# Conditioned wave-kernel attention block followed by a top-two mixture of experts

A Trainium2 kernel in raw Bass, and a series of changes to it. Each change is traced through the code, then its result is given.

Sixteen images are handled as nine units, `NU`, of one or two images, and each of the five engines runs its own unrolled queue in which the stages of neighbouring units overlap. The Vector engine builds attention rows in `AT`, the Tensor engine transposes them through `four_banks` and attends into `pY`, and the Scalar engine evacuates PSUM. For the experts, Tensor puts the mask rows in `pL`, Scalar copies them to `mkT`, and SP writes them to DRAM and reads them back broadcast into `mkb`; units `LATE` and `LAST` broadcast through the Tensor engine instead. `masked` multiplies the masks by `h2T` into `hm[b]`, `back_experts` accumulates in `pE` or `pY`, and `back_moe`, `back_out` and `total` add the result to `x`. All order between engines comes from counting semaphores, and most thresholds are computed from the unit and image numbers.

## The inputs

The reference program's inputs, by name, type and shape:

~~~text
L0_attn_x: float32 [16, 256, 128]
L0_attn_wave_w: float32 [16, 128]
L0_attn_wave_b: float32 [16]
L0_attn_kernel_w: float32 [512, 128]
L0_attn_kernel_b: float32 [512]
L0_attn_out_w: float32 [128, 128]
L0_ffn_router_w: float32 [8, 128]
L0_ffn_router_b: float32 [8]
L0_ffn_expert_w: float32 [8, 128, 128]
L0_ffn_expert_b: float32 [8, 128]
L0_c: float32 [16, 128]
L0_wmod: float32 [128, 768]
~~~

## The kernel

This version passes the check below. Parts that the changes do not touch are left out, as marked.

~~~python
from contextlib import ExitStack
import numpy as np
import concourse.bass as bass
from concourse import mybir
ALU = mybir.AluOpType
ACT = mybir.ActivationFunctionType
AX = mybir.AxisListType
F32 = mybir.dt.float32
BF16 = mybir.dt.bfloat16
I16 = mybir.dt.int16
P = 128
B, L, C = 16, 256, 128
LT = L // P
H, D = 8, 16
S, HALF = 33, 16
E = 8
EM = E - 1
EPS = 1e-5
NP = 3
NW = H * S
HG = 3
NG = -(-H // HG)
UNITS = ((0, 1),) + tuple((i, 2) for i in range(1, B - 1, 2)) + ((B - 1, 1),)
NU = len(UNITS)
BT = 2 * LT
BLK = 6
NB = -(-L // BLK)
SHIFT = 28
STAGES = ((5, 0, 9), (4, 12, 45), (3, 4, 50), (2, 0, 46), (1, 0, 44), (0, 0, 43))
NGRID = 50
WIDE = 64
ROWS = H + 1
RW = ROWS * S
MW = NB * BLK
OVER = MW - L
AW = MW + OVER
END, FAR = 19, 10
FREQ_MID, FREQ_T = 8.5, 7.5
PHASE = 16.0
ROUND = 12582912.0
def constants():
# ... lines 42 to 51 left out
    c["ends"] = np.broadcast_to(np.tile(ends, BT).reshape(1, -1), (P, BT * 2 * END)).astype(np.float32)
    p = np.arange(P, dtype=np.float32)
    c["lcol"] = np.stack([P + p if bt % LT else L - 1 - p for bt in range(BT)], axis=1)
    c["erow"] = np.broadcast_to(np.tile(np.arange(E, dtype=np.float32), NP), (P, NP * E)).copy()
# ... lines 56 to 59 left out
PACKS = {
# ... lines 61 to 68 left out
def build(nc, t):
    ctx = ExitStack()
    with ctx:
        def sb(name, shape, dt=F32):
            return ctx.enter_context(nc.sbuf_tensor(name, shape, dt))
        def bank(name):
            return ctx.enter_context(nc.psum_tensor(name, [P, 512], F32))
        def sem(name):
            return ctx.enter_context(nc.semaphore(name))
        packs, at = {}, {}
        for pack, (rows, columns) in PACKS.items():
            if pack in ("proj", "bias"):
                continue
            packs[pack] = sb(pack, [rows, sum(n for _, n in columns)])
            c0 = 0
            for name, n in columns:
                at[name] = packs[pack][:, c0:c0 + n]
                c0 += n
        ident, xrow, off, lcol, erow = (at[n] for n in ("ident", "xrow", "off", "lcol", "erow"))
        ends = at["ends"].rearrange("p (a s) -> p a s", s=2 * END)
# ... lines 89 to 98 left out
        ebt = sb("ebt", [NP * E, 2, C], BF16); ebp = sb("ebp", [NP * E, C], BF16)
        sel = sb("sel", [NP * E, EM, P], BF16)
        warm = sb("warm", [P, 512], BF16)
        cT = sb("cT", [P, B]); scT = sb("scT", [P, B])
# ... lines 103 to 113 left out
        T = [sb(f"T{i}", [P, BT, ROWS, WIDE]) for i in range(2)]
# ... lines 115 to 123 left out
        AT = sb("AT", [P, BT, H, AW])
        A = [sb(f"A{i}", [P, LT, H, L]) for i in range(2)]
# ... lines 126 to 131 left out
        h2T = sb("h2T", [P, BT * P]); h2L = sb("h2L", [P, L])
        lg = sb("lg", [P, BT, E]); top = sb("top", [P, BT, E]); topi = sb("topi", [P, BT, E], mybir.dt.uint32)
        hit = sb("hit", [P, BT, 2, NP * E], BF16); ident16 = sb("ident16", [P, P], BF16);
        mkT = sb("mkT", [NP * E, BT * P], BF16); mkL = sb("mkL", [NP * E, L], BF16)
        mkb = [sb(f"mkb{i}", [P, EM, BT * P], BF16) for i in range(2)]
        hm = [sb(f"hm{i}", [P, EM, L]) for i in range(2)]
        moeT = sb("moeT", [P, BT * P])
        scratch = nc.dram_tensor("mask_rows", (2, EM, BT * P), BF16, kind="Internal").ap()
        pT = [bank("pT0"), bank("pT1")]
        pR = [bank("pR0"), bank("pR1")]
        pX = bank("pX")
        pY = bank("pY")
        pE = bank("pE")
        pL = bank("pL")
        d_c = sem("d_c"); d_wmod = [sem(f"d_wmod{i}") for i in range(2)]; d_first = sem("d_first"); d_early = sem("d_early"); d_late = sem("d_late"); d_kb = sem("d_kb")
        d_proj = sem("d_proj"); d_bits = sem("d_bits"); d_exp = sem("d_exp")
        d_x = [sem(f"d_x{i}") for i in range(NU)]
        d_mk = sem("d_mk"); d_mkb = [sem(f"d_mkb{i}") for i in range(2)]
        d_out = sem("d_out")
        g_zero = sem("g_zero"); a_zero = sem("a_zero"); a_id = sem("a_id"); v_zero = sem("v_zero")
        v_kbp = sem("v_kbp"); v_ebp = sem("v_ebp"); v_modT = sem("v_modT"); v_gate = sem("v_gate")
        a_silc = sem("a_silc"); t_mod = sem("t_mod")
        v_bs1 = sem("v_bs1"); v_mv1 = sem("v_mv1"); v_ve1 = sem("v_ve1")
        a_sum1 = sem("a_sum1"); a_mu1 = sem("a_mu1"); a_sq1 = sem("a_sq1"); g_ve1 = sem("g_ve1"); g_rs1 = sem("g_rs1"); a_xn1 = sem("a_xn1")
        v_bs2 = sem("v_bs2"); v_mv2 = sem("v_mv2"); v_ve2 = sem("v_ve2")
        a_mu2 = sem("a_mu2"); a_sq2 = sem("a_sq2"); g_ve2 = sem("g_ve2"); g_rs2 = sem("g_rs2"); a_xn2 = sem("a_xn2")
        v_we = sem("v_we"); g_nm1 = sem("g_nm1"); g_nm2 = sem("g_nm2")
        t_xT = sem("t_xT"); a_hT = sem("a_hT"); t_hb = sem("t_hb"); a_hs = sem("a_hs")
        t_row = sem("t_row"); a_row = sem("a_row"); a_th = sem("a_th")
        v_sum = sem("v_sum"); v_f = sem("v_f"); v_fp = sem("v_fp"); v_inv = sem("v_inv"); v_lin = sem("v_lin"); a_u = sem("a_u"); a_uR = sem("a_uR")
        v_eI = sem("v_eI"); v_sc = sem("v_sc"); v_sf = sem("v_sf"); v_near = sem("v_near")
        v_mask = sem("v_mask"); v_lpe = sem("v_lpe"); v_fe = sem("v_fe"); v_pe = sem("v_pe"); v_kap = sem("v_kap")
        a_abs = sem("a_abs"); a_c = sem("a_c"); v_prod = sem("v_prod")
        v_net = sem("v_net"); v_mult = sem("v_mult"); v_end = sem("v_end"); v_endw = sem("v_endw")
        t_A = sem("t_A"); a_A = sem("a_A"); t_ao = sem("t_ao"); a_ao = sem("a_ao"); t_y = sem("t_y"); a_y = sem("a_y")
        a_g = sem("a_g"); t_g = sem("t_g"); v_x2 = sem("v_x2")
        t_x2T = sem("t_x2T"); a_h2T = sem("a_h2T"); t_lg = sem("t_lg"); v_lg = sem("v_lg")
        v_top = sem("v_top"); v_topi = sem("v_topi"); v_hit = sem("v_hit");
        t_mk = sem("t_mk"); a_mk = sem("a_mk"); t_mb = sem("t_mb"); v_hm = sem("v_hm")
        t_moe = sem("t_moe"); a_moe = sem("a_moe"); t_out = sem("t_out"); v_out = sem("v_out")
        block = ctx.enter_context(nc.Block())
        N_ZERO = 5
        LAST = NU - 1
        LATE = NU - 2
        EARLY = 2
        def spread(ap, shape, axis):
            return ap.unsqueeze(axis).to_broadcast(shape)
        def run(i, lag, stage, *args):
            if 0 <= i + lag < NU:
                stage(i + lag, *args)
# ... lines 182 to 184 left out
        def before(n):
            return UNITS[n][0] if n < NU else B
        def tiles(n):
            return LT * UNITS[n][1]
        def of_x(n):
            return x[:, LT * before(n):LT * before(n) + tiles(n), :]
        def rows_of(name, n):
            i0, ni = UNITS[n]
            return t[name][i0:i0 + ni].rearrange("b (t p) c -> p (b t) c", p=P)
        def moe_bank(n):
            return pY if n == LATE else pE
        def h2T_of(n):
            return h2L if n == LAST else h2T
        def mkT_of(n):
            return mkL if n == LAST else mkT
        def four_banks(k):
            return (pT[0], pT[1], pR[0], pR[1])[k % 4]
        def late_image(n, b):
            return before(n) + b - before(LATE)
        def masked_before(img):
            return img + 3 * max(img - before(LATE), 0)
        def scale_of(k, n, b):
            return modT[:, k, before(n) + b:before(n) + b + 1]
# ... lines 208 to 211 left out
        def cells_of(bt):
            return AT[:, bt, :, MW - 1::-1] if bt % LT == 0 else AT[:, bt, :, OVER:AW]
        @block.sync
        def _(sp):
            def load_x(n):
                sp.dma_start(of_x(n), rows_of("x", n)).then_inc(d_x[n], 16)
            load_x(0)
            sp.dma_start(packs["first"][:, :], t["first"]).then_inc(d_first, 16)
            sp.dma_start(proj[:, 0:NW + H], t["proj"][:, 0:NW + H]).then_inc(d_proj, 16)
            sp.dma_start(proj[:, NW + H:NW + 2 * H], t["proj"][:, NW + 32:NW + 40]).then_inc(d_proj, 16)
            load_x(1)
            sp.dma_start(packs["early"][:, :], t["early"]).then_inc(d_early, 16)
            sp.dma_start(bits[:, :, :], t["bits"].rearrange("p (k j) -> p k j", j=NGRID)).then_inc(d_bits, 16)
            sp.dma_start(packs["experts"][:, :], t["experts"]).then_inc(d_exp, 16)
            sp.wait_ge(a_hT, 1)
            load_x(2)
            sp.dma_start(packs["late"][:, :], t["late"]).then_inc(d_late, 16)
            sp.dma_start(rb[:, :], t["rb"].rearrange("(a e) -> a e", a=1).to_broadcast([P, E])).then_inc(d_late, 16)
            for n in range(3, NU):
                load_x(n)
            def masks(n):
                if n >= LATE:
                    return
                w = tiles(n) * P
                sp.wait_ge(a_mk, n + 1)
                if n >= 2:
                    sp.wait_ge(d_mkb[n % 2], 16 * (n // 2))
                sp.dma_start(scratch[n % 2][:, 0:w], mkT[0:EM, 0:w]).then_inc(d_mk, 16)
                sp.wait_ge(d_mk, 16 * (n + 1))
                if n >= 2:
                    sp.wait_ge(v_hm, before(n - 1))
                sp.dma_start(mkb[n % 2][:, :, 0:w], spread(scratch[n % 2][:, 0:w], [P, EM, w], 0)).then_inc(d_mkb[n % 2], 16)
            def store(n):
                sp.wait_ge(v_out, n + 1)
                sp.dma_start(rows_of("out", n), of_x(n)).then_inc(d_out, 16)
            for i in range(-2, NU + 2):
                run(i, -1, masks)
                run(i, -2, store)
            sp.wait_ge(d_out, 16 * NU)
        @block.gpsimd
        def _(pool):
            nc.gpsimd.memset(mhalf[:, :], -0.5).then_inc(g_zero, 1)
            nc.gpsimd.memset(proj[:, NW + 2 * H:RW], 0.0).then_inc(g_zero, 1)
            nc.gpsimd.memset(kbl[:, NW + 2 * H:RW], 0.0).then_inc(g_zero, 1)
            for i in range(2):
                nc.gpsimd.memset(hs[i][:, :, :, :], 0.0).then_inc(g_zero, 1)
            pool.wait_ge(g_zero, 1)
            def variance(w, sq, ve, done, count):
                nc.gpsimd.tensor_scalar(ve[:, 0:w], sq[:, 0:w], 1.0 / C, EPS, ALU.mult, ALU.add).then_inc(done, 1)
                pool.wait_ge(done, count)
# ... lines 262 to 266 left out
            def rstd1(n):
                if n > 0:
                    pool.wait_ge(a_xn1, n)
                if n < EARLY:
                    pool.wait_ge(v_ve1, n + 1)
                else:
                    pool.wait_ge(a_sq1, n - EARLY + 1)
                    variance(tiles(n), sq1, ve1, g_ve1, n - EARLY + 1)
                rstd(n, ve1, rs1, g_rs1, mu1, nm1, g_nm1)
            def rstd2(n):
                if n > 0:
                    pool.wait_ge(a_xn2, n)
                if n < LATE:
                    pool.wait_ge(a_sq2, n + 1)
                    variance(tiles(n), sq2, ve2, g_ve2, n + 1)
                else:
                    pool.wait_ge(v_ve2, n - LATE + 1)
                rstd(n, ve2, rs2, g_rs2, mu2, nm2, g_nm2)
            for i in range(-2, NU + 2):
                run(i, -1, rstd2)
                run(i, 2, rstd1)
        @block.scalar
        def _(act):
# ... lines 290 to 295 left out
            act.dma_start(wmod[:, 2 * C:6 * C], t["wmod"][:, 2 * C:6 * C]).then_inc(d_wmod[1], 16)
            def squares(n, junk, total, mu, meant, count, sq, done):
                w = tiles(n)
                nc.scalar.activation(mu[:, 0:w], total[:, 0:w], ACT.Copy, scale=-1.0 / C).then_inc(meant, 1)
                act.wait_ge(meant, count)
                for bt in range(w):
# ... lines 302 to 318 left out
            def stats2(n):
                act.wait_ge(v_x2, n + 1)
                if n > 0:
                    act.wait_ge(t_x2T, n)
                    act.wait_ge(g_nm2, n)
                squares(n, xn2, sum2, mu2, a_mu2, n + 1, sq2, a_sq2)
            def clear(bt):
                nc.scalar.activation(T[1][:, bt, :, :], spread(warm[:, 0:WIDE], [P, ROWS, WIDE], 1), ACT.Copy).then_inc(a_zero, 1)
            def normal(n, ready, xn, rs, nm, done):
                act.wait_ge(ready, n + 1)
# ... lines 329 to 337 left out
            def norm2(n):
                if n >= LATE:
                    act.wait_ge(t_x2T, n)
                normal(n, g_nm2, xn2, rs2, nm2, a_xn2)
# ... lines 342 to 404 left out
            def front_fall(n):
                w = tiles(n)
                act.wait_ge(a_abs, BLK * (n + 1))
                nc.scalar.activation(c[:, 0:w, :], c[:, 0:w, :], ACT.Relu, bias=1.0, scale=-1.0).then_inc(a_c, 1)
            def mid_A(n, b, halves=(0, 1)):
                img = before(n) + b
                if n > 0:
                    act.wait_ge(t_ao, before(n - 1) + min(b, UNITS[n - 1][1] - 1) + 1)
                for m in halves:
                    for j in range(H // 2):
                        k = 4 * m + j
                        act.wait_ge(t_A, 8 * img + k + 1)
                        nc.scalar.activation(A[b][:, m, 2 * j:2 * j + 2, :].rearrange("p h l -> p (h l)"), four_banks(k)[:, :],
                                             ACT.Copy).then_inc(a_A, 1)
            def mid_ao(n):
                w = tiles(n) * P
                act.wait_ge(t_ao, before(n + 1))
                if n > 0:
                    act.wait_ge(t_y, n)
                nc.scalar.activation(aoT[:, 0:w], pY[:, 0:w], ACT.Copy).then_inc(a_ao, 1)
            def mid_y(n):
                w = tiles(n) * P
                act.wait_ge(t_y, n + 1)
                if n > 0:
                    act.wait_ge(t_g, n)
                nc.scalar.activation(y[:, 0:w], pY[:, 0:w], ACT.Silu).then_inc(a_y, 1)
            def mid_gate(n):
                if n == 0:
                    act.wait_ge(v_gate, 3)
                act.wait_ge(a_y, n + 1)
                for b in range(UNITS[n][1]):
                    nc.scalar.activation(y[:, b * L:(b + 1) * L], y[:, b * L:(b + 1) * L], ACT.Copy,
                                         scale=scale_of(2, n, b)).then_inc(a_g, 1)
            def back_h2T(n):
                act.wait_ge(t_x2T, n + 1)
                if n == 0:
                    act.wait_ge(v_modT, 4)
                if n > 0 and n != LAST:
                    act.wait_ge(v_hm, before(n))
                    act.wait_ge(t_lg, n)
                for b in range(UNITS[n][1]):
                    nc.scalar.activation(h2T_of(n)[:, b * L:(b + 1) * L], pX[:, b * L:(b + 1) * L], ACT.Identity,
                                         bias=scale_of(3, n, b), scale=scale_of(4, n, b)).then_inc(a_h2T, 1)
            def back_mk(n):
                w = tiles(n) * P
                act.wait_ge(t_mk, n + 1)
                if 0 < n < LAST:
                    act.wait_ge(t_moe, before(n))
                    act.wait_ge(d_mk, 16 * n)
                nc.scalar.activation(mkT_of(n)[:, 0:w], pL[0:NP * E, 0:w], ACT.Copy).then_inc(a_mk, 1)
            def back_moe(n):
                if n > 0:
                    act.wait_ge(t_out, n)
                act.wait_ge(t_moe, before(n + 1))
                for b in range(UNITS[n][1]):
                    nc.scalar.activation(moeT[:, b * L:(b + 1) * L], moe_bank(n)[:, b * L:(b + 1) * L], ACT.Copy,
                                         scale=scale_of(5, n, b)).then_inc(a_moe, 1)
            for i in range(-2, LAST):
                second(i, -1, mid_A, 1)
                run(i, 1, front_hT)
                if i == -1:
# ... lines 466 to 477 left out
                run(i, 1, front_row, 3)
                run(i, 1, front_wave)
                if i == -1:
                    clear(3)
                    act.wait_ge(d_first, 16)
                    nc.scalar.activation(ident16[:, :], ident, ACT.Copy).then_inc(a_id, 1)
                run(i, -1, stats2)
                run(i, 0, front_fall)
                if i >= 0:
                    run(i, 1, front_hs)
                run(i, -1, norm2)
                run(i, 2, sums1)
                run(i, -1, back_h2T)
                run(i, 1, front_u)
                if i < 0:
                    run(i, 1, front_hs)
                run(i, 2, squares1)
                run(i, -2, back_moe)
                run(i, 0, mid_A, 0)
                run(i, -1, back_mk)
                run(i, 2, norm1)
                if i == -2:
                    act.wait_ge(v_zero, 1)
                    clear(0)
            mid_A(LATE, 1)
            front_c(LAST, 0, BLK)
            mid_ao(LATE)
            front_fall(LAST)
            mid_y(LATE)
            mid_gate(LATE)
            mid_A(LAST, 0)
            norm2(LATE)
            mid_ao(LAST)
            back_h2T(LATE)
            mid_y(LAST)
            mid_gate(LAST)
            back_mk(LATE)
            back_moe(LATE - 1)
            norm2(LAST)
            back_h2T(LAST)
            back_mk(LAST)
            back_moe(LATE)
            back_moe(LAST)
        @block.vector
        def _(dve):
            def parts_of(x_, rest, parts, done):
                nc.vector.tensor_copy(parts[:, 0, :], x_).then_inc(done, 1)
                dve.wait_ge(done, 1)
                nc.vector.tensor_tensor(rest, x_, parts[:, 0, :], ALU.subtract).then_inc(done, 1)
                dve.wait_ge(done, 2)
                nc.vector.tensor_copy(parts[:, 1, :], rest).then_inc(done, 1)
                dve.wait_ge(done, 3)
                nc.vector.tensor_tensor(parts[:, 2, :], rest, parts[:, 1, :], ALU.subtract).then_inc(done, 1)
            def on_partitions(parts, sums_, out, of_part, done):
                dve.wait_ge(done, 4)
                nc.vector.tensor_scalar(sums_[:, 0, :], parts[:, 0, :], of_part[:, 0:1], None, ALU.mult).then_inc(done, 1)
                dve.wait_ge(done, 5)
                nc.vector.scalar_tensor_tensor(sums_[:, 1, :], parts[:, 1, :], of_part[:, 1:2], sums_[:, 0, :],
                                               ALU.mult, ALU.add).then_inc(done, 1)
                dve.wait_ge(done, 6)
                nc.vector.scalar_tensor_tensor(out, parts[:, 2, :], of_part[:, 2:3], sums_[:, 1, :],
                                               ALU.mult, ALU.add).then_inc(done, 1)
            def start():
# ... lines 541 to 554 left out
            def selectors():
                nc.vector.tensor_copy(sel[:, :, :], spread(ident[0:NP * E, 0:EM], [NP * E, EM, P], 2)).then_inc(v_ebp, 1)
            def expert_weights():
                dve.wait_ge(d_late, 32)
                nc.vector.tensor_tensor(weT[:, 0:EM, :], weT[:, 0:EM, :], spread(weT[:, EM, :], [P, EM, C], 1),
                                        ALU.subtract).then_inc(v_we, 1)
                dve.wait_ge(v_we, 1)
                nc.vector.tensor_scalar(weT[:, EM, :], weT[:, EM, :], 2.0, None, ALU.mult).then_inc(v_we, 1)
            def modulation(part):
                ks = slice(0, 2) if part == 0 else slice(2, 6)
                dve.wait_ge(t_mod, part + 1)
                nc.vector.tensor_copy(modT[:, ks, :].rearrange("p k b -> p (k b)"),
# ... lines 567 to 593 left out
            def stats2(n):
                w = tiles(n)
                dve.wait_ge(v_x2, n + 1)
                for bt in range(w):
                    ins = nc.vector.bn_stats(st2[:, bt, :], of_x(n)[:, bt, :])
                ins.then_inc(v_bs2, 1)
                dve.wait_ge(v_bs2, n - LATE + 1)
                for bt in range(w):
                    ins = nc.vector.bn_aggr(mv2[:, bt, :], st2[:, bt, :])
                ins.then_inc(v_mv2, 1)
                dve.wait_ge(v_mv2, n - LATE + 1)
                dve.wait_ge(g_nm2, n)
                nc.vector.tensor_scalar(mu2[:, 0:w], mv2[:, 0:w, 0], -1.0, None, ALU.mult)
                nc.vector.tensor_scalar(ve2[:, 0:w], mv2[:, 0:w, 1], EPS, None, ALU.add).then_inc(v_ve2, 1)
# ... lines 608 to 626 left out
            def both(n):
                return fe[:, 0:tiles(n), :].rearrange("p a (e s) -> p a e s", e=2)
            def past_ends(n):
# ... lines 630 to 632 left out
                nc.vector.tensor_tensor(both(n), both(n),
                                        spread(lpe[:, 0:w, :], [P, w, 2, END], 3), ALU.add).then_inc(v_pe, 1)
            def ends_of(n):
                dve.wait_ge(v_pe, n + 1)
# ... lines 637 to 645 left out
            def stage_masks(n):
# ... lines 647 to 651 left out
                nc.vector.tensor_tensor(mask[:, :, 0:w, :], spread(eI[:, 0:w, :], [P, nk, w, NGRID], 1),
                                        spread(bits[:, :, :], [P, nk, w, NGRID], 2), ALU.bitwise_and).then_inc(v_mask, 1)
            def offset(n):
                w = tiles(n)
# ... lines 656 to 658 left out
            def cells_from(n):
# ... lines 660 to 663 left out
                nc.vector.tensor_tensor(near[:, 0:w, :], sf[:, 0:w, :], spread(f[:, 0:w], [P, w, NB], 2),
                                        ALU.mult).then_inc(v_near, 1)
            def network(n, stages):
                for k in stages:
                    bit, j0, j1 = STAGES[k]
                    if k == 0:
                        dve.wait_ge(v_mask, n + 1)
                        dve.wait_ge(v_prod, 2 * (n + 1))
                    else:
                        dve.wait_ge(v_net, len(STAGES) * n + k)
                    w = tiles(n)
                    rows = T[n % 2][:, 0:w, 0:H, :]
                    nc.vector.copy_predicated(rows[:, :, :, j0:j1],
                                              spread(mask[:, k, 0:w, j0:j1], [P, w, H, j1 - j0], 2),
                                              rows[:, :, :, j0 + (1 << bit):j1 + (1 << bit)]).then_inc(v_net, 1)
            def product(n, far):
# ... lines 680 to 682 left out
                w = tiles(n)
                prod, side, c0, count = ((prodN, 1, SHIFT + S - END, END), (prodF, 0, SHIFT, FAR))[far]
                nc.vector.tensor_tensor(prod[:, 0:w, :, :], T[n % 2][:, 0:w, 0:H, c0:c0 + count],
                                        spread(kap[:, 0:w, side, 0:count], [P, w, H, count], 2), ALU.mult).then_inc(v_prod, 1)
            def sum_ends(n, far):
                w = tiles(n)
                dve.wait_ge(v_prod, 2 * (n + 1))
                if n > 0:
                    dve.wait_ge(v_end, before(n))
                cells = endw[:, 0:w, :, :].rearrange("p (b t) e h -> p b (t e) h", t=LT)
                own, prod = ((slice(0, 4, 3), prodN), (slice(1, 3), prodF))[far]
                src = prod[:, 0:w, :, :].rearrange("p (b t) h s -> p b t h s", t=LT)
                nc.vector.tensor_reduce(cells[:, :, own, :], src, AX.X, ALU.add).then_inc(v_endw, 1)
            def spread_out(n, bt):
                b = bt // LT
                if bt == 0:
                    dve.wait_ge(v_net, len(STAGES) * (n + 1))
                    dve.wait_ge(a_c, n + 1)
                if n > 0 and bt % LT == 0:
                    dve.wait_ge(t_A, 8 * (before(n - 1) + min(b, UNITS[n - 1][1] - 1) + 1))
                nc.vector.tensor_tensor(
                    cells_of(bt).rearrange("p h (j r) -> p h j r", r=BLK),
                    spread(T[n % 2][:, bt, 0:H, 0:NB], [P, H, NB, BLK], 3),
                    spread(c[:, bt, :].rearrange("p (j r) -> p j r", r=BLK), [P, H, NB, BLK], 1),
                    ALU.mult).then_inc(v_mult, 1)
            def set_ends(n, b):
                dve.wait_ge(v_mult, LT * (before(n) + b + 1))
                dve.wait_ge(v_endw, 2 * (n + 1))
                nc.vector.tensor_copy(AT[:, 2 * b:2 * b + 2, :, OVER:AW:L - 1],
                                      endw[:, 2 * b:2 * b + 2, :, :].rearrange("p t e h -> p t h e")).then_inc(v_end, 1)
            def residual(n):
                dve.wait_ge(t_g, n + 1)
                if n > 0:
                    dve.wait_ge(a_mu2, min(n, LATE))
                for bt in range(tiles(n)):
                    ins = nc.vector.scalar_tensor_tensor(of_x(n)[:, bt, :], pY[:, bt * C:(bt + 1) * C], 1.0, of_x(n)[:, bt, :],
                                                         ALU.mult, ALU.add, accum_out=sum2[:, bt:bt + 1])
                ins.then_inc(v_x2, 1)
            def route(n):
                logits(n)
                best(n)
                hits(n)
            def logits(n):
# ... lines 726 to 729 left out
                nc.vector.tensor_tensor(lg[:, 0:w, :], pL[:, 0:w * E].rearrange("p (a e) -> p a e", e=E),
                                        spread(rb[:, :], [P, w, E], 1), ALU.add).then_inc(v_lg, 1)
            def best(n):
                dve.wait_ge(v_lg, n + 1)
# ... lines 734 to 738 left out
            def hits(n):
                w = tiles(n)
                dve.wait_ge(v_topi, LT * before(n + 1))
                if n > 0:
                    dve.wait_ge(t_mk, n)
                nc.vector.tensor_tensor(hit[:, 0:w, :, :], spread(spread(erow, [P, 2, NP * E], 1), [P, w, 2, NP * E], 1),
                                        spread(topi[:, 0:w, 0:2], [P, w, 2, NP * E], 3), ALU.is_equal).then_inc(v_hit, 1)
            def masked(n, b, quarters=range(4)):
                dve.wait_ge(a_h2T, before(n) + b + 1)
                if n > 0:
                    dve.wait_ge(t_moe, before(n - 1) + min(b, UNITS[n - 1][1] - 1) + 1)
                own = h2T_of(n)[:, b * L:(b + 1) * L]
                if n >= LATE:
                    for k in quarters:
                        dve.wait_ge(t_mb, 4 * late_image(n, b) + k + 1)
                        ne = min(2, EM - 2 * k)
                        nc.vector.tensor_tensor(hm[b][:, 2 * k:2 * k + ne, :],
                                                four_banks(k)[:, 0:ne * L].rearrange("p (e l) -> p e l", e=ne),
                                                spread(own, [P, ne, L], 1), ALU.mult).then_inc(v_hm, 1)
                    return
                if b == 0:
                    dve.wait_ge(d_mkb[n % 2], 16 * (n // 2 + 1))
                nc.vector.tensor_tensor(hm[b][:, :, :], mkb[n % 2][:, :, b * L:(b + 1) * L],
                                        spread(own, [P, EM, L], 1), ALU.mult).then_inc(v_hm, 1)
            def total(n):
                dve.wait_ge(t_out, n + 1)
                nc.vector.tensor_tensor(of_x(n), moe_bank(n)[:, 0:tiles(n) * C].rearrange("p (a c) -> p a c", c=C),
                                        of_x(n),
                                        ALU.add).then_inc(v_out, 1)
            start()
            stats1(0)
            projection_parts()
            modulation(0)
            projection_rows()
            for i in range(-1, LAST):
                run(i, 0, network, range(0, 1))
                if i == -1:
                    stats1(1)
                    expert_parts()
                run(i, 0, sum_ends, 0)
                run(i, 0, network, range(1, 2))
                run(i, 0, sum_ends, 1)
                run(i, 0, network, range(2, 4))
                run(i, -2, masked, 0)
                run(i, 0, network, range(4, 5))
                run(i, -1, residual)
                second(i, -2, masked, 1)
                run(i, 0, network, range(5, 6))
                if i == 0:
                    selectors()
                elif i == 1:
                    expert_weights()
                run(i, 1, line)
# ... lines 792 to 799 left out
                run(i, 1, moves)
                run(i, -1, logits)
                run(i, 1, stage_masks)
                run(i, -1, best)
                run(i, 1, offset)
                run(i, -1, hits)
                second(i, 0, spread_out, 2)
                second(i, 0, spread_out, 3)
                run(i, 1, cells_from)
                second(i, 0, set_ends, 1)
                run(i, -2, total)
                if i == 0:
                    modulation(1)
                    gates()
            network(LAST, range(0, 1))
            sum_ends(LAST, 0)
            network(LAST, range(1, 2))
            sum_ends(LAST, 1)
            network(LAST, range(2, 6))
            masked(LATE - 1, 0)
            spread_out(LAST, 0)
            spread_out(LAST, 1)
            set_ends(LAST, 0)
            residual(LATE)
            stats2(LATE)
            dve.wait_ge(g_rs2, LATE + 1)
            masked(LATE - 1, 1)
            route(LATE)
            residual(LAST)
            stats2(LAST)
            masked(LATE, 0)
            total(LATE - 1)
            masked(LATE, 1, range(0, 2))
            route(LAST)
            masked(LATE, 1, range(2, 4))
            masked(LAST, 0)
            total(LATE)
            total(LAST)
        @block.tensor
        def _(pe):
            mm = nc.tensor.matmul
            def warm_up(count, bank=pE):
                for _ in range(count):
                    mm(bank[:, :], warm[:, 0:P], warm[:, :], start=True, stop=True)
            pe.wait_ge(v_zero, 1)
            warm_up(9)
            pe.wait_ge(a_silc, 1)
            def modulation(part, ks):
                pe.wait_ge(d_wmod[part], 16)
                for k in ks:
                    ins = mm(pL[:, k * B:(k + 1) * B], wmod[:, k * C:(k + 1) * C], scT[:, :], start=True, stop=True)
                ins.then_inc(t_mod, 1)
            modulation(0, range(0, 2))
            warm_up(5)
            pe.wait_ge(d_first, 16)
            def front_xT(n):
# ... lines 856 to 881 left out
            def front_hb(n):
# ... lines 883 to 885 left out
                ins.then_inc(t_hb, 1)
            def mid_A(n, b, m):
                img = before(n) + b
                if m == 0:
                    pe.wait_ge(v_end, img + 1)
                for j in range(H // 2):
                    k = 4 * m + j
                    if 8 * img + k >= 4:
                        pe.wait_ge(a_A, 8 * img + k - 3)
                    if j == 2:
                        pe.wait_ge(a_row, LT * before(min(n + 2, NU)))
                    for a in range(2):
                        for i in range(LT):
                            c0 = (2 * a + i) * P
                            ins = nc.tensor.transpose(four_banks(k)[:, c0:c0 + P],
                                                      AT[:, 2 * b + i, 2 * j + a, OVER + m * P:OVER + (m + 1) * P], ident)
                    ins.then_inc(t_A, 1)
            def mid_attend(n, b, m):
                img = before(n) + b
                pe.wait_ge(a_A, 8 * img + 4 * m + 4)
                if b == 0 and m == 0:
                    pe.wait_ge(a_hs, n + 1)
                    if n > 0:
                        pe.wait_ge(v_x2, n)
                for a in range(2):
                    for j in range(H // 2):
                        hh = 2 * j + a
                        ins = mm(pY[32 * j:32 * j + 32, b * L:(b + 1) * L], hs[n % 2][:, 2 * b + m, hh, :], A[b][:, m, hh, :],
                                 start=(m == 0 and a == 0), stop=(m == LT - 1 and a == 1))
                if m == LT - 1:
                    ins.then_inc(t_ao, 1)
            def mid_y(n):
                w = tiles(n) * P
                if n == 0:
                    pe.wait_ge(d_late, 32)
                pe.wait_ge(a_ao, n + 1)
                mm(pY[:, 0:w], owT, aoT[:, 0:w], start=True, stop=True).then_inc(t_y, 1)
            def mid_gate(n):
                pe.wait_ge(a_g, before(n + 1))
                for bt in range(tiles(n)):
                    ins = nc.tensor.transpose(pY[:, bt * C:(bt + 1) * C], y[:, bt * P:(bt + 1) * P], ident)
                ins.then_inc(t_g, 1)
            def back_x2T(n):
                pe.wait_ge(a_xn2, n + 1)
                pe.wait_ge(a_hs, min(n + 3, NU))
                if n > 0:
                    pe.wait_ge(a_h2T, before(n))
                for bt in range(tiles(n)):
                    ins = nc.tensor.transpose(pX[:, bt * P:(bt + 1) * P], xn2[:, bt, :], ident)
                ins.then_inc(t_x2T, 1)
            def back_logits(n):
                if n == 0:
                    pe.wait_ge(d_late, 32)
                    pe.wait_ge(v_modT, 3)
                pe.wait_ge(a_h2T, before(n + 1))
                if n > 0:
                    pe.wait_ge(a_mk, n)
                for bt in range(tiles(n)):
                    ins = mm(pL[:, bt * E:(bt + 1) * E], h2T_of(n)[:, bt * P:(bt + 1) * P], rwT, start=True, stop=True)
                ins.then_inc(t_lg, 1)
            def back_mk(n):
                pe.wait_ge(v_hit, n + 1)
                if n == 0:
                    pe.wait_ge(a_id, 1)
                for bt in range(tiles(n)):
                    for k in range(2):
                        ins = mm(pL[0:NP * E, bt * P:(bt + 1) * P], hit[:, bt, k, :], ident16[:, :],
                                 start=(k == 0), stop=(k == 1))
                ins.then_inc(t_mk, 1)
            def back_mb(n, b):
                pe.wait_ge(a_mk, n + 1)
                q = late_image(n, b)
                for k in range(4):
                    if q > 0:
                        pe.wait_ge(v_hm, masked_before(before(n) + b - 1) + k + 1)
                    for a in range(min(2, EM - 2 * k)):
                        ins = mm(four_banks(k)[:, a * L:(a + 1) * L], sel[:, 2 * k + a, :], mkT_of(n)[:, b * L:(b + 1) * L],
                                 start=True, stop=True)
                    ins.then_inc(t_mb, 1)
            def back_experts(n, b, own=range(EM)):
                img = before(n) + b
                if own[0] == 0:
                    if b == 0:
                        back_plain(n)
                    if n < LATE:
                        pe.wait_ge(v_hm, img + 1)
                for e in own:
                    if n >= LATE and e % 2 == 0:
                        pe.wait_ge(v_hm, masked_before(img) + e // 2 + 1)
                    ins = mm(moe_bank(n)[:, b * L:(b + 1) * L], weT[:, e, :], hm[b][:, e, :], start=False,
                             stop=(e == EM - 1 and b == UNITS[n][1] - 1))
                if own[-1] == EM - 1:
                    ins.then_inc(t_moe, 1)
            def back_plain(n):
# ... lines 980 to 982 left out
                if n == LATE:
                    pe.wait_ge(v_x2, NU)
                elif n == LAST:
                    pe.wait_ge(v_out, LATE)
                elif n > 0:
                    pe.wait_ge(v_out, n)
                pe.wait_ge(a_mk, n + 1)
                w = tiles(n) * P
                mm(moe_bank(n)[:, 0:w], weT[:, EM, :], h2T_of(n)[:, 0:w], start=True, stop=False)
                mm(moe_bank(n)[:, 0:w], ebp[:, :], mkT_of(n)[:, 0:w], start=False, stop=False)
            def back_out(n):
                pe.wait_ge(a_moe, before(n + 1))
                for bt in range(tiles(n)):
                    ins = nc.tensor.transpose(moe_bank(n)[:, bt * P:(bt + 1) * P], moeT[:, bt * P:(bt + 1) * P], ident)
                ins.then_inc(t_out, 1)
            for i in range(-2, LAST):
                second(i, -1, mid_A, 1, 0)
                run(i, 1, front_xT)
                second(i, -1, mid_A, 1, 1)
                second(i, -1, mid_attend, 1, 0)
                second(i, -1, mid_attend, 1, 1)
# ... lines 1004 to 1011 left out
                if i == -1:
                    warm_up(18)
                run(i, -2, back_experts, 0)
                second(i, -2, back_experts, 1, range(0, 2))
                if i == 1:
                    warm_up(18)
                elif i == 2:
                    warm_up(12, pT[0])
                run(i, -1, back_x2T)
                second(i, -2, back_experts, 1, range(2, EM))
                if 0 < i < 3:
                    warm_up(4, pT[0])
                run(i, -1, back_logits)
                if i == 0:
                    warm_up(38)
                elif i > 0:
                    warm_up(2, pT[0])
                run(i, 0, mid_A, 0, 0)
                run(i, -2, back_out)
                run(i, 0, mid_A, 0, 1)
                run(i, -1, back_mk)
                run(i, 0, mid_attend, 0, 0)
                run(i, 0, mid_attend, 0, 1)
            mid_A(LATE, 1, 0)
            mid_A(LATE, 1, 1)
            mid_attend(LATE, 1, 0)
            mid_attend(LATE, 1, 1)
            warm_up(5, pT[0])
            mid_y(LATE)
            warm_up(6, pT[0])
            back_experts(LATE - 1, 0, range(0, 2))
            mid_gate(LATE)
            back_experts(LATE - 1, 0, range(2, EM))
            mid_A(LAST, 0, 0)
            mid_A(LAST, 0, 1)
            mid_attend(LAST, 0, 0)
            mid_attend(LAST, 0, 1)
            back_experts(LATE - 1, 1, range(0, 1))
            back_x2T(LATE)
            mid_y(LAST)
            back_experts(LATE - 1, 1, range(1, 3))
            back_logits(LATE)
            mid_gate(LAST)
            back_experts(LATE - 1, 1, range(3, 6))
            back_mk(LATE)
            back_experts(LATE - 1, 1, range(6, EM))
            back_mb(LATE, 0)
            back_out(LATE - 1)
            back_experts(LATE, 0, range(0, 4))
            back_x2T(LAST)
            back_experts(LATE, 0, range(4, 6))
            back_logits(LAST)
            back_mb(LATE, 1)
            back_experts(LATE, 0, range(6, EM))
            back_experts(LATE, 1, range(0, 3))
            back_mk(LAST)
            back_experts(LATE, 1, range(3, 6))
            back_mb(LAST, 0)
            back_experts(LATE, 1, range(6, EM))
            back_experts(LAST, 0, range(0, 4))
            back_out(LATE)
            back_experts(LAST, 0, range(4, EM))
            back_out(LAST)
def kernel(L0_attn_x, L0_attn_wave_w, L0_attn_wave_b, L0_attn_kernel_w, L0_attn_kernel_b, L0_attn_out_w,
           L0_ffn_router_w, L0_ffn_router_b, L0_ffn_expert_w, L0_ffn_expert_b, L0_c, L0_wmod):
    import concourse.bacc as bacc
    from concourse.bass_utils import run_bass_kernel_spmd
    a = lambda x: np.ascontiguousarray(np.asarray(x))
    K = L0_attn_kernel_w.shape[0] // H
# ... lines 1081 to 1095 left out
    arrays["eb"] = a(np.tile(np.asarray(L0_ffn_expert_b), (NP, 1)))
# ... lines 1097 to 1102 left out
    for name, v in arrays.items():
        v = a(v)
        feed[f"in_{name}"] = v
        t[name] = nc.dram_tensor(f"in_{name}", v.shape, mybir.dt.from_np(v.dtype), kind="ExternalInput").ap()
    t["mod"] = nc.dram_tensor("mod_rows", (B, 6, C), F32, kind="Internal").ap()
    t["weights"] = nc.dram_tensor("weights", (NW, L), F32, kind="Internal").ap()
    t["out"] = nc.dram_tensor("out_0", (B, L, C), F32, kind="ExternalOutput").ap()
# ... lines 1110 to 1113 left out
~~~

## The check

Each version is built for the chip and then run in the instruction-level simulator with its race detector on. The run must end, and the outputs must be finite and agree with the reference within bounds. A version can fail by a data race (a PSUM bank conflict among them), a semaphore race, a deadlock, NaN or inf, wrong values, a read of memory that it has not written, or a refusal by the build. The simulator fills memory that was never written with NaN and refuses most reads of bytes that still belong to an earlier tile.

## Change 1, to the kernel above

~~~diff
--- before.py
+++ after.py
@@ -147,7 +147,7 @@
         d_proj = sem("d_proj"); d_bits = sem("d_bits"); d_exp = sem("d_exp")
         d_x = [sem(f"d_x{i}") for i in range(NU)]
         d_mk = sem("d_mk"); d_mkb = [sem(f"d_mkb{i}") for i in range(2)]
-        d_out = sem("d_out")
+        d_mkl = sem("d_mkl"); d_out = sem("d_out")
         g_zero = sem("g_zero"); a_zero = sem("a_zero"); a_id = sem("a_id"); v_zero = sem("v_zero")
         v_kbp = sem("v_kbp"); v_ebp = sem("v_ebp"); v_modT = sem("v_modT"); v_gate = sem("v_gate")
         a_silc = sem("a_silc"); t_mod = sem("t_mod")
@@ -240,7 +240,10 @@
                 sp.wait_ge(d_mk, 16 * (n + 1))
                 if n >= 2:
                     sp.wait_ge(v_hm, before(n - 1))
-                sp.dma_start(mkb[n % 2][:, :, 0:w], spread(scratch[n % 2][:, 0:w], [P, EM, w], 0)).then_inc(d_mkb[n % 2], 16)
+                parts = ((0, L, d_mkb[n % 2]), (L, w, d_mkl)) if n == LATE - 1 else ((0, w, d_mkb[n % 2]),)
+                for c0, c1, landed in parts:
+                    sp.dma_start(mkb[n % 2][:, :, c0:c1],
+                                 spread(scratch[n % 2][:, c0:c1], [P, EM, c1 - c0], 0)).then_inc(landed, 16)
             def store(n):
                 sp.wait_ge(v_out, n + 1)
                 sp.dma_start(rows_of("out", n), of_x(n)).then_inc(d_out, 16)
@@ -493,8 +496,12 @@
                     run(i, 1, front_hs)
                 run(i, 2, squares1)
                 run(i, -2, back_moe)
-                run(i, 0, mid_A, 0)
-                run(i, -1, back_mk)
+                run(i, 0, mid_A, 0, (0,))
+                if i == LATE:
+                    back_mk(LATE - 1)
+                run(i, 0, mid_A, 0, (1,))
+                if i < LATE:
+                    run(i, -1, back_mk)
                 run(i, 2, norm1)
                 if i == -2:
                     act.wait_ge(v_zero, 1)
@@ -505,6 +512,7 @@
             front_fall(LAST)
             mid_y(LATE)
             mid_gate(LATE)
+            back_moe(LATE - 1)
             mid_A(LAST, 0)
             norm2(LATE)
             mid_ao(LAST)
@@ -512,7 +520,6 @@
             mid_y(LAST)
             mid_gate(LAST)
             back_mk(LATE)
-            back_moe(LATE - 1)
             norm2(LAST)
             back_h2T(LAST)
             back_mk(LAST)
@@ -758,6 +765,8 @@
                     return
                 if b == 0:
                     dve.wait_ge(d_mkb[n % 2], 16 * (n // 2 + 1))
+                elif n == LATE - 1:
+                    dve.wait_ge(d_mkl, 16)
                 nc.vector.tensor_tensor(hm[b][:, :, :], mkb[n % 2][:, :, b * L:(b + 1) * L],
                                         spread(own, [P, EM, L], 1), ALU.mult).then_inc(v_hm, 1)
             def total(n):
@@ -815,20 +824,20 @@
             sum_ends(LAST, 0)
             network(LAST, range(1, 2))
             sum_ends(LAST, 1)
-            network(LAST, range(2, 6))
             masked(LATE - 1, 0)
+            network(LAST, range(2, 4))
+            masked(LATE - 1, 1)
+            network(LAST, range(4, 6))
             spread_out(LAST, 0)
             spread_out(LAST, 1)
             set_ends(LAST, 0)
             residual(LATE)
             stats2(LATE)
-            dve.wait_ge(g_rs2, LATE + 1)
-            masked(LATE - 1, 1)
             route(LATE)
             residual(LAST)
             stats2(LAST)
+            total(LATE - 1)
             masked(LATE, 0)
-            total(LATE - 1)
             masked(LATE, 1, range(0, 2))
             route(LAST)
             masked(LATE, 1, range(2, 4))
@@ -1028,35 +1037,35 @@
                     warm_up(2, pT[0])
                 run(i, 0, mid_A, 0, 0)
                 run(i, -2, back_out)
+                if i == LATE:
+                    back_mk(LATE - 1)
                 run(i, 0, mid_A, 0, 1)
-                run(i, -1, back_mk)
+                if i < LATE:
+                    run(i, -1, back_mk)
                 run(i, 0, mid_attend, 0, 0)
                 run(i, 0, mid_attend, 0, 1)
             mid_A(LATE, 1, 0)
             mid_A(LATE, 1, 1)
             mid_attend(LATE, 1, 0)
             mid_attend(LATE, 1, 1)
-            warm_up(5, pT[0])
+            back_experts(LATE - 1, 0, range(0, 4))
             mid_y(LATE)
-            warm_up(6, pT[0])
-            back_experts(LATE - 1, 0, range(0, 2))
+            back_experts(LATE - 1, 0, range(4, EM))
             mid_gate(LATE)
-            back_experts(LATE - 1, 0, range(2, EM))
+            back_experts(LATE - 1, 1)
+            warm_up(8, pT[0])
             mid_A(LAST, 0, 0)
             mid_A(LAST, 0, 1)
+            back_out(LATE - 1)
             mid_attend(LAST, 0, 0)
             mid_attend(LAST, 0, 1)
-            back_experts(LATE - 1, 1, range(0, 1))
             back_x2T(LATE)
             mid_y(LAST)
-            back_experts(LATE - 1, 1, range(1, 3))
             back_logits(LATE)
             mid_gate(LAST)
-            back_experts(LATE - 1, 1, range(3, 6))
+            warm_up(4, pT[0])
             back_mk(LATE)
-            back_experts(LATE - 1, 1, range(6, EM))
             back_mb(LATE, 0)
-            back_out(LATE - 1)
             back_experts(LATE, 0, range(0, 4))
             back_x2T(LAST)
             back_experts(LATE, 0, range(4, 6))
~~~

The change splits unit LATE - 1's `mkb` load in two, giving the second half `d_mkl`, and moves that unit's `back_mk`, `masked`, `back_experts`, `back_moe`, `back_out` and `total` earlier. Two things are to be checked: whether each `masked(LATE - 1, b)` reads only `mkb` columns whose load its waits cover, and whether every wait in the new orders is met by an instruction not queued behind it.

Unit `LATE - 1` is 6, with `w` 512 and `L` 256. SP awaits `d_mkb[0]` at 48; the first DMA then fills columns 0 to 255 and raises it to 64, the value `masked(6, 0)` awaits. The second fills 256 to 511 and alone raises `d_mkl` to 16, which the new `elif` awaits when `b` is 1. Each awaited count has one DMA behind it, so each half read has landed.

`back_mk(6)` stands between the halves of `mid_A(LATE, 0)` on both engines; Tensor's awaits `v_hit` at 7, which needs no second-half copy, and Tensor's second half awaits `a_A` at 105 to 108, the first half's copies, so both engines get past it. Vector issues both `masked(6, b)` ahead of `residual(LATE)`; they await `t_moe` at 10 and 11, from unit 5.

`v_hm` thus reaches 13, and Tensor completes `back_experts(6, 1)` ahead of `mid_A(LAST, 0, 0)`. Scalar's `back_moe(6)` finds `t_moe` at 13 and raises `a_moe` to 13, then copies `mid_A(LAST, 0)`. `back_out(6)` raises `t_out` to 7 for `total(6)`, which stands behind `residual(LAST)`; its `t_g` of 9 needs no product of unit 7. Every wait is met.

Verdict: it passes the check.

Result: the version passed the check.

## Change 2, to the kernel above

~~~diff
--- before.py
+++ after.py
@@ -240,7 +240,9 @@
                 sp.wait_ge(d_mk, 16 * (n + 1))
                 if n >= 2:
                     sp.wait_ge(v_hm, before(n - 1))
-                sp.dma_start(mkb[n % 2][:, :, 0:w], spread(scratch[n % 2][:, 0:w], [P, EM, w], 0)).then_inc(d_mkb[n % 2], 16)
+                for c0, c1 in ((0, L), (L, w)) if n == LATE - 1 else ((0, w),):
+                    sp.dma_start(mkb[n % 2][:, :, c0:c1],
+                                 spread(scratch[n % 2][:, c0:c1], [P, EM, c1 - c0], 0)).then_inc(d_mkb[n % 2], 16)
             def store(n):
                 sp.wait_ge(v_out, n + 1)
                 sp.dma_start(rows_of("out", n), of_x(n)).then_inc(d_out, 16)
@@ -493,8 +495,12 @@
                     run(i, 1, front_hs)
                 run(i, 2, squares1)
                 run(i, -2, back_moe)
-                run(i, 0, mid_A, 0)
-                run(i, -1, back_mk)
+                run(i, 0, mid_A, 0, (0,))
+                if i == LATE:
+                    back_mk(LATE - 1)
+                run(i, 0, mid_A, 0, (1,))
+                if i < LATE:
+                    run(i, -1, back_mk)
                 run(i, 2, norm1)
                 if i == -2:
                     act.wait_ge(v_zero, 1)
@@ -815,8 +821,10 @@
             sum_ends(LAST, 0)
             network(LAST, range(1, 2))
             sum_ends(LAST, 1)
-            network(LAST, range(2, 6))
             masked(LATE - 1, 0)
+            network(LAST, range(2, 4))
+            masked(LATE - 1, 1)
+            network(LAST, range(4, 6))
             spread_out(LAST, 0)
             spread_out(LAST, 1)
             set_ends(LAST, 0)
~~~

The change splits unit LATE - 1's `mkb` load into two DMAs on `d_mkb[n % 2]`, places Scalar's `back_mk(LATE - 1)` between `mid_A` halves, and adds `masked(LATE - 1, 1)` inside `network(LAST)`, keeping the later call. Two things are to be checked: whether the `d_mkb` wait in `masked` proves the columns read have landed, and whether `v_hm` still counts one increment per product awaited.

Units 0, 2 and 4 bring `d_mkb[0]` to 48, and SP awaits 48 before loading unit 6. It then issues two DMAs with no wait between them, each adding 16 to the same semaphore, so the count runs to 80. `masked(LATE - 1, 0)` awaits 16 * (6 // 2 + 1) = 64; `masked(LATE - 1, 1)` awaits nothing on it, the line being under `if b == 0`.

The Trainium skill's page "DMA: Bandwidth & Descriptors" states that each participating engine posts its own increment and that, with two DMAs in flight on one semaphore, the later one's early completions can fill the count meant for the earlier. The 16 increments from 48 to 64 need not all come from the first DMA, so 64 proves neither columns 0 to 255 nor 256 to 511 landed. That is a semaphore race, and a chip could read stale masks.

For `v_hm`, `masked(LATE - 1, 1)` now runs twice and makes 13 and 14, while `back_experts(LATE, 0, range(0, 4))` awaits 14 for image 13's first product, now increment 15. This second fault comes later: on Vector the wait for 64 is issued ahead of both of those calls.

Verdict: it fails with a semaphore race.

Result: the version failed with a semaphore race.

~~~text
SemaphoreRace: DVE (I-2179) waits for semaphore $120 d_mkb0 >= 64, which can be met by SP (I-117) (incremented it to 64) and also by SP (I-118) (incremented it to 80): on hardware the wait may pass after either.
~~~

## Change 3, to the kernel above

~~~diff
--- before.py
+++ after.py
@@ -815,8 +815,10 @@
             sum_ends(LAST, 0)
             network(LAST, range(1, 2))
             sum_ends(LAST, 1)
-            network(LAST, range(2, 6))
             masked(LATE - 1, 0)
+            network(LAST, range(2, 4))
+            masked(LATE - 1, 1)
+            network(LAST, range(4, 6))
             spread_out(LAST, 0)
             spread_out(LAST, 1)
             set_ends(LAST, 0)
~~~

The change issues `masked(LATE - 1, 0)` before stages 2 to 5 of `network(LAST)` and adds `masked(LATE - 1, 1)` between them, keeping the call after `stats2(LATE)`. Two things are to be checked: whether each `v_hm` threshold in `back_experts` and `back_mb` still stands for the product it guards, and whether `hm[1]` is written only when no matmul of `back_experts` may be reading it.

`v_hm` stands at 11 after unit 5. `masked(LATE - 1, 0)` makes it 12, the call between the `network` parts makes it 13, and the call kept after `stats2(LATE)` makes it 14. `back_experts(LATE - 1, 1, range(0, 1))` awaits `img + 1`, which is 13, so the first call alone satisfies it. `back_experts(LATE, 0, range(0, 4))` awaits 14 for image 13's first product, which is now increment 15; that second fault stands later in Tensor's queue than the one below.

`hm[1]` is written by both calls. The kept call follows `residual(LATE)` and `stats2(LATE)` on Vector and awaits `g_rs2` at 8, `a_h2T` at 13 and `t_moe` at 11, unit 5's count. On Tensor, `mid_attend(LAST, 0, 0)` awaits `v_x2` at 8, the end of `residual(LATE)`, and `back_experts(LATE - 1, 1, range(0, 1))` comes behind it.

Tensor therefore knows Vector only through `residual(LATE)`. The kept call's write lies eleven instructions further on: four `bn_stats`, four `bn_aggr`, two `tensor_scalar`, then the product. Nothing orders it against the matmul that reads `hm[1]`, so the two race.

Verdict: it fails with a data race.

Result: the version failed with a data race.

~~~text
RaceCondition: Single-core race (core 0)
READ(hm1) without proper synchronization with prior op WRITE(hm1) which is DVE instruction #443, but this READ is only synchronized with DVE instructions through #432.
Prior Instruction I-2214 : DVE TensorTensor wait:S[t_moe]>=11 out=[dt.float32@hm1_set:[[1792, 128], [1, 1792]]] in=[dt.bfloat16@mkb0_set+256:[[3584, 128], [512, 7], [1, 256]], dt.float32@h2T_set+256:[[512, 128], [0, 7], [1, 256]]] op=AluOpType.mult  update:S[v_hm]++1
Current Instruction I-4014 :  PE Matmult wait:S[v_hm]>=13 out=[dt.float32@pE_set+256:[[512, 128], [1, 256]]] in=[dt.float32@hm1_set:[[1792, 128], [1, 256]], dt.float32@late_set+160:[[1184, 128], [1, 128]]] start_tensor_calc=False stop_tensor_calc=False tile_size=(128, 128) tile_position=(0, 0) 
~~~
